# A change to a kernel

A Trainium2 kernel in raw Bass. Each change is traced through the code before it is run; then its result is given, and at the end why.

## The inputs

From the reference program:

~~~python
kernel_name = 'mk_adaln_d1_jaxref_r8_f4a0f6'
~~~

The reference program's inputs, by name, type and shape:

~~~text
L0_attn_x: float32 [2, 1024, 256]
L0_attn_Wq: float32 [256, 2048]
L0_attn_bq: float32 [2048]
L0_attn_Wk: float32 [256, 2048]
L0_attn_bk: float32 [2048]
L0_attn_Wv: float32 [256, 2048]
L0_attn_bv: float32 [2048]
L0_attn_Wo: float32 [2048, 256]
L0_attn_bo: float32 [256]
L0_ffn_wq_gate: int32 [704, 256]
L0_ffn_s_gate: float32 [704]
L0_ffn_wq_up: int32 [704, 256]
L0_ffn_s_up: float32 [704]
L0_ffn_wq_down: int32 [256, 704]
L0_ffn_s_down: float32 [256]
L0_c: float32 [2, 256]
L0_wmod: float32 [256, 1536]
~~~

## The kernel

This version passes the check below. Parts that the changes do not touch are left out, as marked.

~~~python
from contextlib import ExitStack
import numpy as np
import concourse.bass as bass
from concourse import mybir
F32 = mybir.dt.float32
F32R = mybir.dt.float32r
BF16 = mybir.dt.bfloat16
I32 = mybir.dt.int32
ALU = mybir.AluOpType
ACT = mybir.ActivationFunctionType
AX = mybir.AxisListType.X
P = 128
BATCH, SEQ, DIM = 2, 1024, 256
HEADS, DH = 16, 128
# ... lines 15 to 17 left out
KT = DIM // P
NQ = SEQ // P
NTT = TOK // P
CH = 512
NCH = TOK // CH
HM = (HID + P - 1) // P
HLAST = HID - (HM - 1) * P
FULL = HM - 1
PAIRS = HEADS // 2
UNITS = 2 * BATCH
# ... lines 28 to 30 left out
SCALE = DH ** -0.5
# ... lines 32 to 34 left out
COL_BQ, COL_BK, COL_BV = 0, HEADS, 2 * HEADS
COL_C = 3 * HEADS
COL_SG = COL_C + BATCH * KT
COL_SU = COL_SG + HM
COL_SD = COL_SU + HM
NCOLS = COL_SD + KT
SROWS = NCOLS - COL_SG
MOD_SA, MOD_CA, MOD_SB, MOD_CB, MOD_GA, MOD_GB = (KT * j for j in range(6))
LATE_PAIRS = [(which, p) for p in range(HM // 2) for which in range(2)]
DOWN_PAIRS = HM // 2
GU = 8
# ... lines 46 to 63 left out
T_GROUPS = [0 if s in SIDE_STEPS else (t + 4) // 4 for s, t in enumerate(ORDER)]
T_UNIT = sum(T_GROUPS)
def first_group(u, step):
    here = T_GROUPS if u != ALL_UNITS - 1 else [(t + 4) // 4 for t in ORDER]
    return sum(here[:step])
# ... lines 69 to 107 stand in the diff
        make:W10- turn:3.1 turn:4.0 make:W11- scores:6 make:D1 turn:5.0 scores:7 make:D2 turn:5.1""",
    SCALAR_PLAN: """out:K0+ exp:7- turn:6.0- exp:0 out:Q0+ turn:7.0- turn:7.1- high:P0- turn:0.0 exp:1 exp:2
        high:P1- turn:1.0 turn:1.1 exp:3 turn:2.0 exp:4 gated:0 out:D0 turn:3.0
        exp:5 turn:3.1 turn:4.0 out:D1 exp:6 turn:5.0 out:D2 turn:5.1""",
    VECTOR_PLAN: """largest:3 max:0 turn:6.0- turn:7.0- turn:7.1- max:1 low:P0- max:2 turn:0.0 moments:0
        low:P1- max:3 sum:W00- turn:1.0 width:X max:4 turn:1.1 turn:2.0 sum:W01- max:5 turn:3.0 sum:W10- turn:3.1 turn:4.0
        sum:W11- max:6 max:7 turn:5.0 turn:5.1"""}
ENDING = {
    TENSOR_PLAN: """turn:6.0- turn:7.0- turn:7.1- make:P0- make:P1- xn2:0 xn2:1 make:W00- make:W01- make:W10- make:W11-
        xn2:2 xn2:3 ffn:0 ffn:1 ffn:2 ffn:3 ffn:4 ffn:5""",
    SCALAR_PLAN: """exp:7- turn:6.0- turn:7.0- turn:7.1- silu_table:0 high:P0- normal:0 normal:1 normal:2 normal:3
        normal:4 normal:5 normal:6 normal:7 high:P1- h2out:0 h2out:1 h2out:2 silu:0 h2out:3 silu:1 gu:0 silu:2 gu:1 silu:3 gu:2
# ... lines 120 to 128 stand in the diff
    plan = last.get(u, {}).get(plan, plan)
    for token in plan.split():
        what, name = token.rstrip("+-").split(":")
        v = u + {"+": 1, "-": -1}.get(token[-1], 0)
        if what == "split":
            which = "QKVO".index(name)
            n = v // UNITS + (which != WO)
            if v % UNITS == (0 if which == WO else 2) and n < PAIRS and v < ALL_UNITS:
                out.append((what, which, n))
        elif name[0] in "LDXB":
            kind = {"L": "late", "D": "down", "X": "width", "B": "bias"}[name[0]]
            out.append((what, v, (kind, int(name[1:] or 0))))
        elif what in ("float", "largest", "moments", "newton", "normal", "ffn", "silu", "gu", "xn", "xout", "xlow",
                      "gates", "bias", "gated", "xn2", "h2out", "silu_table", "mods"):
            out.append((what, v, (int(name),)))
        elif name[0] in "KQ":
# ... lines 145 to 148 left out
        elif what in ("side", "back"):
# ... lines 150 to 165 left out
FIRST_QK = [("qk", 0, 1, 0), ("qk", 0, 0, 0), ("qk", 0, 1, 1), ("qk", 0, 0, 1)]
FIRST_V = [("v", 0, 0), ("v", 0, 1)]
BEFORE_LOOP = FIRST_QK + FIRST_V + [piece for what, _, piece in unit_plan(TENSOR_PLAN, 0) if what == "make"]
PIECES = FIRST_QK + FIRST_V + [piece for u in range(ALL_UNITS + 1) for what, _, piece in unit_plan(TENSOR_PLAN, u)
                               if what == "make"]
PIECE_AT = {piece: n for n, piece in enumerate(PIECES)}
RANK = {piece: sum(other[0] == piece[0] for other in PIECES[:n]) for piece, n in PIECE_AT.items()}
PER_PASS = {"qk": 4 * UNITS, "v": 2 * UNITS, "pv": 2 * UNITS, "wo": 4 * UNITS, "gate": 0, "bias": 0, "late": 0, "down": 0, "width": 0}
PIECES_PER_PASS = sum(PER_PASS.values())
class Span:
# ... lines 176 to 180 left out
    def count(self, n, per_round):
        return n if self.i is None else self.i * per_round + (n - per_round)
    def pieces(self, piece):
        return self.count(PIECE_AT[piece] + 1, PIECES_PER_PASS)
    def rank(self, piece, more=0):
        return self.count(RANK[piece] + more, PER_PASS[piece[0]])
    def bank(self, piece):
        return PIECE_AT[piece] % 2
    def before(self, piece):
        n = PIECE_AT[piece]
        return PIECES[n - 2] if n >= 2 else None
    def tiles(self, u, step):
        return self.count(u * NQ + step, TILES)
    def passes(self, n):
# ... lines 195 to 200 stand in the diff
        return self.count((u + 1) * each, UNITS * each)
def unit_batch(u):
    return u // 2 % BATCH
def build(nc, x, wq, bq, wk, bk, wv, bv, wo, bo, wq_gate, s_gate, wq_up, s_up, wq_down, s_down, c, wmod,
          cos, sin, out):
    with ExitStack() as ctx:
        def sem(name):
            return ctx.enter_context(nc.semaphore(name))
        base = (nc.sbuf_base + 31) // 32 * 32
        KB = 1024
        A_HTH, A_HTL, A_Y = 0, 16 * KB, 32 * KB
        A_QK, A_V, A_PT = 48 * KB, 80 * KB, 112 * KB
        A_W, A_ROPE, A_RAW, A_P, A_SMALL = 148 * KB, 172 * KB, 188 * KB, 194 * KB, 194 * KB + 512 * P_BLOCKS
# ... lines 214 to 216 left out
        def at(name, offset, shape, dt):
            return nc.alloc_sbuf_tensor_at(name, shape, dt, offset=base + offset)
# ... lines 219 to 221 left out
            small_at[0] += (size + 31) // 32 * 32
            return t
        hT_hi = at("hT_hi", A_HTH, [P, KT, TOK], F32R)
        hT_lo = at("hT_lo", A_HTL, [P, KT, TOK], F32R)
# ... lines 226 to 231 stand in the diff
        pT_lo = at("pT_lo", A_PT + 18 * KB, [P, NQ + 1, CH], F32R)
        w_hi = at("w_hi", A_W, [P, 3, KT, 2 * DH], F32R)
        w_lo = at("w_lo", A_W + 6 * KB, [P, 3, KT, 2 * DH], F32R)
        wo_hi = at("wo_hi", A_WO, [P, 2, DIM], F32R)
        wo_lo = at("wo_lo", A_WO + 2 * KB, [P, 2, DIM], F32R)
        o_hi = at("o_hi", A_O, [P, 2, CH], F32R)
        o_lo = at("o_lo", A_O + 4 * KB, [P, 2, CH], F32R)
        cos_sb = at("cos_sb", A_ROPE, [P, SEQ], F32)
        sin_sb = at("sin_sb", A_ROPE + 4 * KB, [P, SEQ], F32)
        straight = at("straight", A_ROPE + 8 * KB, [P, 2, CH], F32)
        swapped = at("swapped", A_ROPE + 12 * KB, [P, 2, CH], F32)
# ... lines 243 to 250 left out
        cols = small("cols", [P, NCOLS], F32)
        bq_s = small("bq_s", [P, HEADS], F32)
# ... lines 253 to 310 left out
        largest = small("largest", [P, 7], F32)
# ... lines 312 to 318 left out
        ps_r = ctx.enter_context(nc.psum_tensor("ps_r", [P, 2, CH], F32))
# ... lines 320 to 330 left out
        raw_ready = [sem(f"raw_{x}_ready") for x in ("wq", "wk", "wv", "wo")]
# ... lines 332 to 337 left out
        mod_ready = sem("mod_ready")
# ... lines 339 to 349 left out
        w_hi_ready = [sem(f"{x}_hi_ready") for x in ("wq", "wk", "wv", "wo")]
        w_ready = [sem(f"{x}_ready") for x in ("wq", "wk", "wv", "wo")]
        scores_ready = sem("scores_ready")
        max_ready = sem("max_ready")
        exp_ready = sem("exp_ready")
# ... lines 355 to 360 stand in the diff
        side_hi_ready = {t: sem(f"side_hi_ready{t}") for t in SIDE}
        side_ready = {t: sem(f"side_ready{t}") for t in SIDE}
        piece_made = sem("piece_made")
        y_added = sem("y_added")
        straight_ready = sem("straight_ready")
        swapped_ready = [sem(f"swapped_ready{n}") for n in range(2)]
        first_swapped = [sem(f"first_swapped{n}") for n in range(4)]
        rotated = sem("rotated")
        qk_sum = sem("qk_sum")
        qk_hi_ready = sem("qk_hi_ready")
        qk_ready = sem("qk_ready")
# ... lines 372 to 416 left out
        w_buffers = [(w_raw[:, j, :, :], w_hi[:, j, :, :], w_lo[:, j, :, :]) for j in range(3)]
# ... lines 418 to 428 left out
        def rope_buffers(piece):
            return (straight_b, swapped_b) if piece in FIRST_QK[2:] else (straight, swapped)
# ... lines 431 to 454 left out
        def _(sp):
            def load_w(j, n):
# ... lines 457 to 460 left out
                sp.dma_start(w_buffers[j][0], src).then_inc(raw_ready[j], 16)
            def load_x(n):
                sp.dma_start(x_in[:, 4 * n:4 * n + 4, :], x_t[:, 4 * n:4 * n + 4, :]).then_inc(x_ready[n], 16)
            def load_mod(j, part, done):
                sp.dma_start(wmod_a[:, :, j, :], wmod_t[:, :, part, :]).then_inc(done, 16)
            sp.dma_start(c_rows[:, :], c.rearrange("b (k p) -> (b k) p", p=P)).then_inc(c_ready, 16)
# ... lines 467 to 477 left out
            sp.dma_start(cos_sb[:, :], cos).then_inc(tables_ready, 16)
            sp.dma_start(sin_sb[:, :], sin).then_inc(tables_ready, 16)
# ... lines 480 to 482 left out
            for j, part in enumerate((2, 5)):
                sp.dma_start(wmod_g[:, :, j, :], wmod_t[:, :, part, :]).then_inc(wmod_b_ready, 16)
            sp.wait_ge(zeroed, 1)
            for src, r0 in ((s_gate, 0), (s_up, HM)):
                sp.dma_start(s_rows[r0:r0 + HM - 1, :], src[0:(HM - 1) * P].rearrange("(m p) -> m p", p=P))\
                    .then_inc(s_rows_ready, 16)
                sp.dma_start(s_rows[r0 + HM - 1:r0 + HM, 0:HLAST],
                             src[(HM - 1) * P:HID].rearrange("(a p) -> a p", a=1)).then_inc(s_rows_ready, 16)
            sp.dma_start(s_rows[2 * HM:SROWS, :], s_down.rearrange("(k p) -> k p", p=P)).then_inc(s_rows_ready, 16)
            def swap_halves(ps, piece):
# ... lines 493 to 498 stand in the diff
                        .then_inc(first_swapped[RANK[piece]] if piece in FIRST_QK else swapped_ready[q], 16)
            def move_squares(ps, u, step):
                t = ORDER[step]
                sp.wait_ge(squares_ready, ps.sides(u, step, 1))
                sp.dma_start(side_out[SIDE.index(t)], squares[:, 0:(t + 1) * P]).then_inc(side_written[t], 16)
            def move_back(ps, u, step):
                t = ORDER[step]
                sp.wait_ge(side_written[t], ps.units_done(u, 16))
                dst = side_p[SIDE_SLOT[t]][:, 0:(t + 1) * P].rearrange("p (i f) -> p i f", i=P // SQUARE)
                src = side_out[SIDE.index(t)].rearrange("(i p) (j f) -> j p i f", p=SQUARE, j=P // SQUARE)
                for j in range(P // SQUARE):
                    sp.dma_start(dst[j * SQUARE:j * SQUARE + SQUARE, :, :], src[j]).then_inc(side_landed[t], 16)
            def run(ps):
                for u in ps.units:
# ... lines 513 to 520 left out
                    if n < PAIRS and u % UNITS == 1:
                        for j, shared in ((WK, WK), (WQ, WQ), (WV, WO)):
                            sp.wait_ge(w_ready[shared], ps.passes(n))
                            load_w(j, ps.passes(n))
                    if n < PAIRS and u % UNITS == 2:
                        sp.wait_ge(w_ready[WV], ps.passes(n + 1))
# ... lines 527 to 531 left out
            sp.dma_start(wo_all[:, :, :], wo_t).then_inc(wo_all_ready, 16)
            sp.wait_ge(w_ready[WV], 1)
# ... lines 534 to 537 left out
            sp.wait_ge(piece_made, PIECE_AT[("qk", ALL_UNITS - 3, 0, 1)] + 1)
            for n, src in enumerate((wq_gate, wq_up)):
                sp.dma_start(int_main[n][:, :, :], src[0:4 * P, :].rearrange("(m p) d -> p m d", p=P))\
                    .then_inc(ints_ready[n], 16)
                sp.dma_start(int_rest[:, n, 0, :], src[4 * P:5 * P, :]).then_inc(ints_ready[2], 16)
                sp.dma_start(int_rest[0:HLAST, n, 1, :], src[5 * P:HID, :]).then_inc(ints_ready[2], 16)
            run(Span(ALL_UNITS - 3, ALL_UNITS - 2))
            for j in range(4):
                sp.wait_ge(w_ready[j], PAIRS)
            down_src = wq_down.rearrange("(k p) h -> p k h", p=P)
            sp.dma_start(int_down[:, :, 0:HID], down_src).then_inc(ints_ready[3], 16)
            sp.dma_start(int_down[:, :, HID:HM * P], down_src[:, :, FULL * P:HID]).then_inc(ints_ready[3], 16)
            run(Span(ALL_UNITS - 2, ALL_UNITS - 1))
            def load_x2(n):
                sp.dma_start(x2[:, 4 * n:4 * n + 4, :], x_t[:, 4 * n:4 * n + 4, :]).then_inc(x2_in_ready[n], 16)
            sp.wait_ge(scores_ready, (ALL_UNITS - 1) * NQ)
            load_x2(0)
            load_x2(1)
            sp.wait_ge(scores_ready, ALL_UNITS * NQ)
            load_x2(2)
            load_x2(3)
            for first, size in OUT_TILES:
                sp.wait_ge(out_ready, first + size)
                sp.dma_start(out_t[:, first:first + size, :], y[:, first:first + size, :]).then_inc(stored, 16)
            sp.wait_ge(stored, 16 * len(OUT_TILES))
        @block.gpsimd
        def _(pool):
            pool.memset(s_rows[:, :], 0.0).then_inc(zeroed, 1)
            pool.memset(largest[:, :], 0.0).then_inc(largest_cleared, 1)
# ... lines 567 to 570 left out
                               pattern=[[-1, P]], channel_multiplier=1).then_inc(consts_ready, 1)
            pool.affine_select(out=mask_wide[:, SEQ - P:SEQ], in_=mask_wide[:, SEQ - P:SEQ], compare_op=ALU.is_ge,
                               fill=MASKED, base=0, pattern=[[-1, P]], channel_multiplier=1).then_inc(mask_ready, 1)
            def w_low(j, n):
                raw, hi, lo = w_buffers[j]
# ... lines 576 to 594 stand in the diff
                    pool.wait_ge(hT_ready, GROUPS4)
                pool.wait_ge(side_hi_ready[t], ps.units_done(u))
                pool.tensor_tensor(turned_at(t, 0, t + 1)(pT_lo).rearrange("p k (i c) -> p k i c", c=SQUARE), from_squares(side_p[SIDE_SLOT[t]], t)[:, t::-1, :, :],
# ... lines 598 to 604 stand in the diff
                buf = rope_buffers(piece)[1][:, n % 2, :]
                pool.wait_ge(first_swapped[n], 32)
                pool.tensor_tensor(buf, buf, sin_sb[:, piece[3] * CH:piece[3] * CH + CH], ALU.mult).then_inc(rotated, 1)
            def run(ps):
                for what, x, piece in ps.work(POOL_PLAN):
                    if what == "rotate":
                        rotate(ps, piece)
                    elif what == "low":
                        qk_low(ps, piece)
                    elif what == "side":
# ... lines 615 to 628 left out
            def add_rows(n, chain):
# ... lines 630 to 632 left out
                pool.tensor_tensor(x2[part], x2[part], y[part], ALU.add).then_inc(x2_ready, 1)
            def gate_wo():
                hi, lo = wo_hi[:, 1, :], wo_lo[:, 1, :]
                pool.wait_ge(piece_made, PIECE_AT[("wo", ALL_UNITS - 3, 1, 1)] + 1)
                pool.tensor_tensor(gated[:, :], hi.bitcast(F32), lo.bitcast(F32), ALU.add).then_inc(pool_chain, 1)
                pool.wait_ge(pool_chain, 5)
                pool.tensor_tensor(gated[:, :], gated[:, :], g_row[0][:, 1, :], ALU.mult).then_inc(gated_ready, 1)
            def gate_wo_low():
                pool.wait_ge(gated_hi_ready, 1)
                pool.tensor_tensor(wo_lo[:, 1, :], gated[:, :], wo_hi[:, 1, :].bitcast(F32), ALU.subtract).then_inc(wo_gated, 1)
# ... lines 643 to 658 left out
            def h2_low(n):
                pool.wait_ge(h2_hi_ready, n + 1)
                part = (slice(None), n % KT, slice(n // KT * CH, n // KT * CH + CH))
                pool.tensor_tensor(hT_lo[part], h2_at(n), hT_hi[part].bitcast(F32), ALU.subtract).then_inc(h2_ready, 1)
# ... lines 663 to 676 left out
            for n in range(NCH * HM - 2):
# ... lines 678 to 683 left out
                low = gu_lo[:, n % GU, :]
                if size == HLAST:
                    low = gu_hi[HLAST:P, n % GU, :]
                    pool.wait_ge(gu_split, n)
                pool.tensor_tensor(low, gu_at(n, size), gu_hi[0:size, n % GU, :].bitcast(F32), ALU.subtract)\
                    .then_inc(gu_split, 1)
                if size == HLAST:
                    pool.wait_ge(gu_split, n + 1)
        @block.scalar
# ... lines 693 to 710 stand in the diff
                                     ps_r[:, ps.bank(piece), :].rearrange("p (b n) -> p b n", b=BATCH), ACT.Copy)\
                    .then_inc(g_ready, 1)
            def qk_high(ps, piece):
# ... lines 714 to 720 stand in the diff
                nc.scalar.activation(v_hi[:, pb % BATCH, 2 * j:2 * j + 2, :],
                                     ps_r[:, ps.bank(piece), :].rearrange("p (t n) -> p t n", t=2),
                                     ACT.Copy).then_inc(v_hi_ready, 1)
            def o_high(ps, piece):
                act.wait_ge(piece_made, ps.pieces(piece))
                nc.scalar.activation(o_hi[:, piece[2], :], ps_r[:, ps.bank(piece), :], ACT.Copy).then_inc(o_hi_ready, 1)
            def col_out(first, size, n, src):
                act.wait_ge(cols_turned, n)
                nc.scalar.activation(cols[:, first:first + size], src[:, 0:size], ACT.Copy).then_inc(cols_ready, 1)
            def mod_out(n, src):
                first, last = ((MOD_SA, MOD_SB), (MOD_SB, MOD_GB + KT))[n]
                nc.scalar.activation(mod[:, first:last, :], src[:, 0:(last - first) * BATCH].rearrange("p (j b) -> p j b", b=BATCH),
                                     ACT.Copy).then_inc(mod_ready, 1)
# ... lines 734 to 745 left out
            def h_out(n):
# ... lines 747 to 752 left out
                nc.scalar.activation(hT_hi[:, k, n // KT * CH:n // KT * CH + CH], src, ACT.Identity, bias=shift,
                                     scale=gain).then_inc(hhi_ready, 1)
            col_out(COL_C, BATCH * KT, 1, ps_s[:, 0, COLS_BANK[0]:SEQ])
            act.wait_ge(cols_ready, 1)
            nc.scalar.activation(tanh_c[:, :], cols[:, COL_C:COL_SG], ACT.Tanh, scale=0.5).then_inc(tanh_ready, 1)
# ... lines 758 to 792 left out
            def turn_out(ps, u, step, j):
                k0, k1 = groups_of(ORDER[step])[j]
                act.wait_ge(turned, ps.groups(u, step, j + 1))
                nc.scalar.activation(
                    turned_at(ORDER[step], k0, k1)(pT_hi),
                    ps_t[:, (first_group(u, step) + j) % 2, 0:(k1 - k0) * P].rearrange("p (k q) -> p k q", q=P),
                    ACT.Copy).then_inc(pT_hi_ready, 1)
# ... lines 800 to 833 left out
            def down_out(ps, piece):
                n, bank = piece[1], ps.bank(piece)
# ... lines 836 to 838 left out
            def normal(t):
                act.wait_ge(rstd2_ready, t // 8 + 1)
                nc.scalar.activation(xn2[t // 4][:, t % 4, :], x2[:, t, :], ACT.Identity, bias=shift_x2[:, t:t + 1],
                                     scale=rstd[:, t:t + 1]).then_inc(xn2_ready, 1)
            def h2_parts(n, src):
# ... lines 844 to 846 left out
                nc.scalar.activation(hT_hi[:, k, n // KT * CH:n // KT * CH + CH], src, ACT.Identity, bias=shift,
                                     scale=gain).then_inc(h2_hi_ready, 1)
# ... lines 849 to 853 left out
            def gate_silu(n):
# ... lines 855 to 859 left out
                nc.scalar.activation(silu_g[0:size, n % 2, :], ps_s[0:size, n % 2, 0:CH], ACT.Silu,
                                     scale=cols[0:size, COL_SG + m:COL_SG + m + 1])\
# ... lines 862 to 876 left out
            def do(ps, what, x, piece):
# ... lines 878 to 899 left out
                elif what == "gated":
                    act.wait_ge(gated_ready, 1)
                    nc.scalar.activation(wo_hi[:, 1, :], gated[:, :], ACT.Copy).then_inc(gated_hi_ready, 1)
# ... lines 903 to 926 left out
        def _(dve):
# ... lines 928 to 943 left out
            def spreads(last, tiles):
# ... lines 945 to 949 left out
                nc.vector.tensor_scalar(var[:, part], mv[:, part, 1], EPS, None, ALU.add).then_inc(var_ready, 1)
# ... lines 951 to 967 left out
            nc.vector.tensor_scalar(silu_c[:, :], silu_c[:, :], 0.5, None, ALU.mult).then_inc(silu_ready, 1)
            norm(x_in, lambda t: xn[:, t, :], range(NTT // 2), lambda n: dve.wait_ge(x_ready[n], 16), xn_ready)
            def gains(n):
                part = (slice(None), slice((MOD_CA, MOD_CB)[n], (MOD_CA, MOD_CB)[n] + KT), slice(None))
                dve.wait_ge(mod_ready, n + 1)
                nc.vector.tensor_scalar(mod[part], mod[part], 1.0, None, ALU.add).then_inc(gain_ready, 1)
            gains(0)
            dve.wait_ge(cols_ready, 2)
            nc.vector.tensor_scalar(bq_s[:, :], cols[:, COL_BQ:COL_BQ + HEADS], SCALE, None, ALU.mult).then_inc(bq_ready, 1)
            def h_low(n):
                dve.wait_ge(hhi_ready, n + 1)
# ... lines 979 to 984 stand in the diff
                    dve.wait_ge(x_ready[2 + n // 2], 16)
                    for t in range(NTT // 2 + 2 * n, NTT // 2 + 2 * n + 4):
                        last = nc.vector.bn_stats(bn[:, t, :], x_in[:, t, :])
                h_low(n)
            spreads(last, range(NTT // 2, NTT))
            reciprocal_roots(range(NTT // 2, NTT))
            nc.vector.scalar_tensor_tensor(shift_x2[:, late], mv[:, late, 0], -1.0, rstd[:, late], ALU.mult, ALU.mult)\
                .then_inc(shift_ready, 1)
            def qk_add(ps, piece):
                q = RANK[piece] % 2
# ... lines 995 to 1000 stand in the diff
                part = (slice(None), pb % BATCH, slice(2 * j, 2 * j + 2), slice(None))
                nc.vector.tensor_tensor(v_lo[part], ps_r[:, ps.bank(piece), :].rearrange("p (t n) -> p t n", t=2),
                                        v_hi[part].bitcast(F32), ALU.subtract).then_inc(v_ready, 1)
            def o_low(ps, piece):
                chunk = piece[2]
                dve.wait_ge(o_hi_ready, ps.rank(piece, 1))
                nc.vector.tensor_tensor(o_lo[:, chunk, :], ps_r[:, ps.bank(piece), :], o_hi[:, chunk, :].bitcast(F32),
                                        ALU.subtract).then_inc(o_ready, 1)
            def cosine(n):
                buf = rope_buffers(FIRST_QK[n])[0][:, n % 2, :]
                dve.wait_ge(first_swapped[n], 32)
                link(nc.vector.tensor_tensor(buf, buf, cos_sb[:, FIRST_QK[n][3] * CH:FIRST_QK[n][3] * CH + CH], ALU.mult))
            def first_low(n):
                _, unit, which, chunk = FIRST_QK[n]
                dve.wait_ge(qk_hi_ready, n + 1)
                hi, lo = qk_at(unit % 2, which, chunk * CH, CH)
                nc.vector.tensor_tensor(lo, rope_buffers(FIRST_QK[n])[0][:, n % 2, :], hi.bitcast(F32), ALU.subtract)\
                    .then_inc(qk_ready, 1)
# ... lines 1019 to 1037 left out
            def bias_row(ps, piece):
# ... lines 1039 to 1046 left out
            def gate_columns():
                gains(1)
                dve.wait_ge(cols_ready, 3)
                gates, scaled = mod[:, MOD_GA:MOD_GB + KT, :], mod[:, MOD_GB:MOD_GB + KT, :]
# ... lines 1051 to 1054 left out
                nc.vector.tensor_tensor(scaled, scaled, cols[:, COL_SD:COL_SD + KT, None].broadcast_to([P, KT, BATCH]),
                                        ALU.mult).then_inc(gates_ready, 1)
            def turn_low(ps, u, step, j):
# ... lines 1058 to 1062 left out
                nc.vector.tensor_tensor(
                    turned_at(t, k0, k1)(pT_lo),
                    ps_t[:, (first_group(u, step) + j) % 2, 0:(k1 - k0) * P].rearrange("p (k q) -> p k q", q=P),
                    turned_at(t, k0, k1)(pT_hi).bitcast(F32), ALU.subtract).then_inc(pT_ready, 1)
# ... lines 1067 to 1079 left out
            def wo_add(ps, piece):
                _, u, chunk, j = piece
# ... lines 1082 to 1088 left out
                total = y
                if u == ALL_UNITS - 1:
                    dve.wait_ge(x2_ready, 3 + chunk)
                    total = x2
# ... lines 1093 to 1133 left out
            def weights_max(which):
# ... lines 1135 to 1143 left out
                else:
                    link(nc.vector.tensor_reduce(largest[:, 6:7], f_down[:, :, :].rearrange("p k h -> p (k h)"), AX, ALU.max,
                                                 apply_absolute_value=True))
                    nc.vector.tensor_reduce(largest_of[:, :], largest[:, :], AX, ALU.max).then_inc(largest_ready, 1)
# ... lines 1148 to 1164 left out
            def do(ps, what, x, piece):
# ... lines 1166 to 1177 left out
                elif what == "width":
                    weights_width(ps, piece)
                elif what == "ffn":
                    gate_times_up(*piece)
                elif what == "xlow":
# ... lines 1183 to 1190 stand in the diff
            run(Span(0, 1))
            with dve.Fori(0, LAST) as i:
                run(Span(1, 1 + UNITS, i))
            run(Span(1 + LAST * UNITS, ALL_UNITS + 1))
            def finish(first, size, src):
                part = (slice(None), slice(first, first + size), slice(None))
                link(nc.vector.tensor_tensor(src, src, g_row[1][:, first // NQ, None, :].broadcast_to([P, size, DIM]), ALU.mult))
                ins = nc.vector.tensor_tensor(y[part], src, x2[part], ALU.add)
# ... lines 1199 to 1210 left out
            nc.vector.tensor_tensor(gu_lo[:, (last - 1) % GU, :], gu_at(last - 1, P),
                                    gu_hi[:, (last - 1) % GU, :].bitcast(F32), ALU.subtract).then_inc(gu_split, 1)
            dve.wait_ge(gu_hi_ready, last + 1)
            dve.wait_ge(gu_split, last)
            nc.vector.tensor_tensor(gu_hi[HLAST:P, last % GU, :], gu_at(last, HLAST),
                                    gu_hi[0:HLAST, last % GU, :].bitcast(F32), ALU.subtract).then_inc(gu_split, 1)
# ... lines 1217 to 1220 left out
        def _(pe):
# ... lines 1222 to 1230 left out
                    return nc.tensor.matmul(out, slo, mhi, start=False, stop=last)
                return nc.tensor.matmul(out, shi, mlo, start=False, stop=last)
            def wait_bank(ps, piece):
                old = ps.before(piece)
# ... lines 1235 to 1241 stand in the diff
                    pe.wait_ge(o_ready, ps.rank(old, 1))
                elif old[0] == "gate":
                    pe.wait_ge(g_ready, ps.rank(old, 1))
                elif old[0] == "late":
                    pe.wait_ge(late_full, old[1] + 1)
                elif old[0] == "down":
                    pe.wait_ge(down_full, old[1] + 1)
                elif old[0] == "width":
                    pe.wait_ge(wide_ready, 1)
                elif old[0] == "bias":
                    pe.wait_ge(attn_bias_ready, old[1] + 1)
                else:
                    pe.wait_ge(y_added, ps.rank(old, 2))
# ... lines 1255 to 1258 left out
            def make(ps, piece):
                wait_bank(ps, piece)
                dst = ps_r[:, ps.bank(piece), :]
                if piece[0] == "qk":
                    _, u, which, chunk = piece
                    if u % UNITS == 0 and chunk == 0:
                        pe.wait_ge(w_ready[which], ps.passes(u // UNITS + 1))
# ... lines 1266 to 1268 left out
                elif piece[0] == "v":
                    _, pb, j = piece
                    if pb == 1:
                        pe.wait_ge(hT_ready, GROUPS4 // 2 + KT * (j // 2 + 1))
                    if pb % BATCH == 0 and j == 0:
                        pe.wait_ge(w_ready[WV], ps.passes(pb // BATCH + 1))
# ... lines 1275 to 1279 left out
                elif piece[0] == "pv":
                    _, u, chunk = piece
                    b, d0 = unit_batch(u), u % 2 * DH
                    if u % 2 == 0 and chunk == 0:
                        pe.wait_ge(v_ready, ps.rank(("v", u // 2, 3), 1))
# ... lines 1285 to 1304 left out
                elif piece[0] == "down":
                    pe.wait_ge(wf_ready[3], 1)
                    for m in (2 * piece[1], 2 * piece[1] + 1):
                        for k in range(KT):
                            at_ = m % 2 * DIM + k * P
# ... lines 1310 to 1326 left out
                else:
                    _, u, chunk, j = piece
# ... lines 1329 to 1340 left out
            def scores(ps, u, step):
# ... lines 1342 to 1354 left out
            def turn(ps, u, step, j):
# ... lines 1356 to 1359 left out
                bank = (first_group(u, step) + j) % 2
# ... lines 1361 to 1364 left out
                for k in range(k0, k1):
                    at_ = (k if t < 4 else k0 + k1 - 1 - k) - k0
# ... lines 1367 to 1372 left out
            def modulation(n, dst):
                for j in ((0, 1), (2, 3, 4, 5))[n]:
                    for k in range(KT):
                        for kk in range(KT):
                            at_ = (KT * (j - 2 * n) + k) * BATCH
# ... lines 1378 to 1461 left out
            def down_part(out, t, chunk, m, wide_weights):
                slot, at_ = (chunk * HM + m) % GU, t * P
                hi, lo = gu_hi[:, slot, at_:at_ + P], gu_lo[:, slot, at_:at_ + P]
# ... lines 1465 to 1495 left out
            def gate_up_part(dst, chunk, k, weights, wide_weights):
                hi, lo = h_at(k, chunk * CH, CH)
# ... lines 1498 to 1533 left out
def rotary_tables():
    inv_freq = np.float32(1.0) / (10000.0 ** (np.arange(0, DH, 2) / DH)).astype(np.float32)
    freqs = np.arange(SEQ, dtype=np.float32)[None, :] * inv_freq[:, None]
    cos = np.cos(freqs.astype(np.float64)).astype(np.float32)
# ... lines 1538 to 1542 left out
def kernel(**inputs):
# ... lines 1544 to 1547 left out
    cos, sin = rotary_tables()
# ... lines 1549 to 1556 left out
~~~

## The check

Each version is built for the chip and then run in the instruction-level simulator with its race detector on. The run must end, and the outputs must be finite and agree with the reference within bounds. A version can fail by a data race, a semaphore race, a deadlock, NaN or inf, wrong values, a read of memory that it has not written, or a refusal by the build. The simulator fills memory that was never written with NaN and refuses most reads of bytes that still belong to an earlier tile.

## Change 1, to the kernel above

~~~diff
--- before.py
+++ after.py
@@ -69,39 +69,37 @@
 T_TOTAL = (ALL_UNITS - 1) * T_UNIT + first_group(ALL_UNITS - 1, NQ)
 WQ, WK, WV, WO = range(4)
 TENSOR_PLAN = """make:K0+ make:Q0+ scores:0 turn:6.0- turn:7.0- scores:1 scores:2 turn:7.1- make:P0- turn:0.0
-        make:P1- scores:3 make:W00- make:K1+ scores:4 make:W01- turn:2.0 make:Q1+
-        make:W10- scores:5 make:W11- make:V0 turn:4.0 scores:6 make:V1 turn:5.0 scores:7
-        turn:5.1"""
-SCALAR_PLAN = """out:K0+ exp:7- turn:6.0- exp:0 split:V out:Q0+ turn:7.0- turn:7.1- high:P0- turn:0.0 exp:1 exp:2
-        high:P1- high:K0+ high:Q0+ exp:3 out:K1+ split:K turn:2.0 exp:4 out:Q1+
-        split:Q side:1 exp:5 turn:4.0 high:V0 high:K1+ high:V1 turn:5.0 exp:6 split:O side:3 turn:5.1 high:Q1+"""
-VECTOR_PLAN = """max:0 turn:6.0- turn:7.0- turn:7.1- max:1 low:P0- add:K0+ max:2 side:1 turn:0.0 add:Q0+ low:P1- max:3
-        sum:W00- max:4 sum:W01- turn:2.0 sum:W10- side:3 max:5 sum:W11- add:K1+
-        turn:4.0 max:6 low:V0 add:Q1+ low:V1 max:7 turn:5.0 turn:5.1"""
-POOL_PLAN = """rotate:K0+ split:V rotate:Q0+ low:K0+ low:Q0+ rotate:K1+ split:K rotate:Q1+ split:Q low:K1+ side:1 low:Q1+
+        make:K1+ scores:3 make:Q1+ scores:4 make:P1- make:W00- turn:2.0 scores:5 make:W01- make:W10- turn:4.0 make:V0
+        scores:6 make:W11- make:V1 turn:5.0 scores:7 turn:5.1"""
+SCALAR_PLAN = """out:K0+ exp:7- out:Q0+ turn:6.0- exp:0 turn:7.0- turn:7.1- split:V exp:1 exp:2 high:P0- turn:0.0
+        high:K0+ out:K1+ high:Q0+ out:Q1+ exp:3 split:K exp:4 split:Q high:K1+ high:P1- turn:2.0 high:Q1+
+        side:1 exp:5 turn:4.0 high:V0 side:3 exp:6 split:O high:V1 turn:5.0 turn:5.1"""
+VECTOR_PLAN = """cos:K0+ cos:Q0+ max:0 turn:6.0- max:1 turn:7.0- max:2 turn:7.1- low:P0- side:1 turn:0.0 cos:K1+ max:3
+        cos:Q1+ max:4 side:3 low:P1- sum:W00- turn:2.0 max:5 split:Q sum:W01- sum:W10- turn:4.0 low:V0 max:6 sum:W11- low:V1
+        max:7 turn:5.0 turn:5.1"""
+POOL_PLAN = """rotate:K0+ rotate:Q0+ low:K0+ low:Q0+ split:V rotate:K1+ rotate:Q1+ split:K low:K1+ low:Q1+ side:1
         side:3 split:O"""
-SYNC_PLAN = """swap:K0+ swap:Q0+ side:1 back:1 swap:K1+ swap:Q1+ side:3 back:3"""
+SYNC_PLAN = """swap:K0+ swap:Q0+ side:1 swap:K1+ swap:Q1+ back:1 side:3 back:3"""
 PLANS_0 = {
     TENSOR_PLAN: """make:P0- make:P1- mods:1 scores:0 xn:4 make:K0+ xn:5 scores:1 make:Q0+ xn:6 xn:7 scores:2 scores:3
         make:B0 turn:0.0 make:B1 scores:4 make:K1+ turn:2.0 scores:5 make:Q1+ make:V0
         turn:4.0 scores:6 make:V1 turn:5.0 scores:7 turn:5.1""",
     SCALAR_PLAN: """exp:0 out:K0+ xout:4 xout:5 exp:1 out:Q0+ xout:6 xout:7 exp:2 turn:0.0 exp:3 high:K0+ high:Q0+
         side:1 exp:4 out:K1+ turn:2.0 out:Q1+ exp:5 turn:4.0 high:V0 high:V1 high:K1+ turn:5.0 exp:6 split:O side:3 turn:5.1 high:Q1+""",
-    VECTOR_PLAN: """max:0 max:1 xlow:4 xlow:5 max:2 side:1 max:3 add:K0+ xlow:6 xlow:7 turn:0.0 sum:B0 add:Q0+ sum:B1
-        max:4 gates:0 turn:2.0 side:3 max:5
-        turn:4.0 max:6 low:V0 add:K1+ low:V1 max:7 turn:5.0 add:Q1+ turn:5.1""",
-    POOL_PLAN: """rotate:K0+ rotate:Q0+ low:K0+ low:Q0+ rotate:K1+ rotate:Q1+ low:K1+ side:1 low:Q1+ side:3 bias:0 split:O"""}
+    VECTOR_PLAN: """max:0 cos:K0+ max:1 xlow:4 cos:Q0+ xlow:5 max:2 side:1 max:3 xlow:6 xlow:7 turn:0.0 sum:B0 sum:B1
+        max:4 gates:0 cos:K1+ turn:2.0 side:3 max:5 cos:Q1+
+        turn:4.0 max:6 low:V0 low:V1 max:7 turn:5.0 turn:5.1""",
+    POOL_PLAN: """rotate:K0+ rotate:Q0+ low:K0+ low:Q0+ rotate:K1+ rotate:Q1+ low:K1+ low:Q1+ side:1 side:3 bias:0 split:O"""}
 PLANS_30 = {
     TENSOR_PLAN: """make:K0+ make:Q0+ scores:0 turn:6.0- turn:7.0- scores:1 scores:2 turn:7.1- make:P0- turn:0.0
-        make:P1- scores:3 make:W00- make:K1+ scores:4 make:W01- turn:2.0 make:Q1+
-        make:W10- scores:5 make:W11- make:L0 make:L1 turn:4.0 scores:6 make:L2 make:L3 turn:5.0 scores:7
-        make:L4 turn:5.1 make:L5""",
-    SCALAR_PLAN: """out:K0+ exp:7- turn:6.0- exp:0 out:Q0+ turn:7.0- turn:7.1- float:3 high:P0- turn:0.0 exp:1 exp:2
-        high:P1- high:K0+ high:Q0+ exp:3 out:K1+ turn:2.0 exp:4 out:Q1+
-        side:1 exp:5 out:L0 turn:4.0 out:L1 high:K1+ out:L2 turn:5.0 out:L3 exp:6 side:3 turn:5.1 out:L4 high:Q1+ out:L5""",
-    VECTOR_PLAN: """largest:0 max:0 turn:6.0- turn:7.0- turn:7.1- max:1 low:P0- add:K0+ max:2 side:1 turn:0.0 add:Q0+ largest:1
-        low:P1- max:3 sum:W00- max:4 sum:W01- turn:2.0 sum:W10- side:3 max:5 sum:W11- add:K1+
-        turn:4.0 max:6 largest:2 add:Q1+ max:7 turn:5.0 turn:5.1"""}
+        make:K1+ scores:3 make:Q1+ scores:4 make:P1- make:W00- turn:2.0 scores:5 make:W01- make:W10- turn:4.0 make:L0 make:W11-
+        make:L1 scores:6 make:L2 make:L3 turn:5.0 scores:7 make:L4 turn:5.1 make:L5""",
+    SCALAR_PLAN: """out:K0+ exp:7- out:Q0+ turn:6.0- exp:0 turn:7.0- turn:7.1- float:3 exp:1 exp:2 high:P0- turn:0.0
+        high:K0+ out:K1+ high:Q0+ out:Q1+ exp:3 exp:4 high:K1+ high:P1- turn:2.0 high:Q1+
+        side:1 exp:5 turn:4.0 out:L0 out:L1 out:L2 turn:5.0 out:L3 exp:6 side:3 turn:5.1 out:L4 out:L5""",
+    VECTOR_PLAN: """cos:K0+ cos:Q0+ largest:0 max:0 turn:6.0- max:1 turn:7.0- max:2 turn:7.1- low:P0- side:1 turn:0.0 cos:K1+ max:3
+        cos:Q1+ max:4 side:3 low:P1- sum:W00- turn:2.0 max:5 sum:W01- sum:W10- largest:1 turn:4.0 max:6 sum:W11- largest:2 max:7
+        turn:5.0 turn:5.1"""}
 PLANS_31 = {
     TENSOR_PLAN: """make:K0+ make:Q0+ scores:0 turn:6.0- turn:7.0- scores:1 scores:2 turn:7.1- make:P0- turn:0.0
         make:P1- scores:3 turn:1.0 make:W00- make:X scores:4 turn:1.1 turn:2.0 make:W01- scores:5 make:D0 turn:3.0
@@ -120,9 +118,9 @@
         silu:4 gu:3 silu:5 gu:4""",
     VECTOR_PLAN: """turn:6.0- turn:7.0- turn:7.1- moments:1 newton:0 low:P0- low:P1- sum:W00- sum:W01-
         sum:W10- sum:W11- moments:2 ffn:0 ffn:1 moments:3 ffn:2 newton:2 ffn:3 ffn:4 ffn:5"""}
-UNIT_29 = {SCALAR_PLAN: """out:K0+ exp:7- turn:6.0- exp:0 out:Q0+ turn:7.0- turn:7.1- high:P0- turn:0.0 exp:1 float:0 exp:2
-        high:P1- high:K0+ high:Q0+ exp:3 float:1 out:K1+ turn:2.0 exp:4 out:Q1+ float:2
-        side:1 exp:5 turn:4.0 high:V0 high:K1+ high:V1 turn:5.0 exp:6 side:3 turn:5.1 high:Q1+"""}
+UNIT_29 = {SCALAR_PLAN: """out:K0+ exp:7- out:Q0+ turn:6.0- exp:0 turn:7.0- turn:7.1- exp:1 exp:2 high:P0- turn:0.0
+        high:K0+ out:K1+ high:Q0+ out:Q1+ exp:3 float:0 exp:4 high:K1+ high:P1- turn:2.0 float:1 high:Q1+
+        side:1 exp:5 turn:4.0 high:V0 float:2 side:3 exp:6 high:V1 turn:5.0 turn:5.1"""}
 def unit_plan(plan, u):
     out = []
     last = {0: PLANS_0, ALL_UNITS - 3: UNIT_29, ALL_UNITS - 2: PLANS_30, ALL_UNITS - 1: PLANS_31, ALL_UNITS: ENDING}
@@ -195,6 +193,10 @@
         return self.count(n, 1)
     def groups(self, u, step, more=0):
         return self.count(u * T_UNIT + first_group(u, step) + more, UNITS * T_UNIT)
+    def swaps(self, piece, earlier=0):
+        return self.count((RANK[piece] - 4 - earlier) // 2 * 32 + 32, PER_PASS["qk"] // 2 * 32)
+    def cosines(self, piece):
+        return self.count(RANK[piece] - 3, PER_PASS["qk"])
     def sides(self, u, step, more=0):
         return self.count(u * N_SIDE + sum(s < step for s in SIDE_STEPS) + more, UNITS * N_SIDE)
     def units_done(self, u, each=1):
@@ -226,6 +228,7 @@
         y = at("y", A_Y, [P, NTT, DIM], F32)
         qk_hi = at("qk_hi", A_QK, [P, 2, 2, SEQ], F32R)
         qk_lo = at("qk_lo", A_QK + 16 * KB, [P, 2, 2, SEQ], F32R)
+        qk_cos = at("qk_cos", A_QK + 16 * KB, [P, 2, 2, SEQ], F32)
         v_hi = at("v_hi", A_V, [P, BATCH, NQ, 2 * DH], F32R)
         v_lo = at("v_lo", A_V + 16 * KB, [P, BATCH, NQ, 2 * DH], F32R)
         pT_hi = at("pT_hi", A_PT, [P, NQ + 1, CH], F32R)
@@ -355,6 +358,7 @@
         turned = sem("turned")
         pT_hi_ready = sem("pT_hi_ready")
         pT_ready = sem("pT_ready")
+        cos_ready = sem("cos_ready")
         squares_ready = sem("squares_ready")
         side_written = {t: sem(f"side_written{t}") for t in SIDE}
         side_landed = {t: sem(f"side_landed{t}") for t in SIDE}
@@ -493,6 +497,9 @@
                 q = RANK[piece] % 2
                 src, dst = rope_buffers(piece)
                 sp.wait_ge(straight_ready, ps.rank(piece, 1))
+                if RANK[piece] >= 6:
+                    sp.nop(nofuse=True)
+                    sp.wait_ge(qk_ready, ps.rank(piece, -1))
                 half = DH // 2
                 for a, b in ((0, half), (half, 0)):
                     sp.dma_start(dst[a:a + half, q, :], src[b:b + half, q, :])\
@@ -576,19 +583,19 @@
                 pool.wait_ge(w_hi_ready[j], n + 1)
                 pool.tensor_tensor(lo, raw, hi.bitcast(F32), ALU.subtract).then_inc(w_ready[j], 1)
             def rotate(ps, piece):
-                q, chunk = RANK[piece] % 2, piece[3]
-                pool.wait_ge(swapped_ready[q], ps.count((RANK[piece] - 4) // 2 * 32 + 32, PER_PASS["qk"] // 2 * 32))
-                cs = slice(chunk * CH, chunk * CH + CH)
-                pool.tensor_tensor(swapped[:, q, :], swapped[:, q, :], sin_sb[:, cs], ALU.mult)
-                pool.tensor_tensor(straight[:, q, :], straight[:, q, :], cos_sb[:, cs], ALU.mult).then_inc(rotated, 1)
+                _, unit, which, chunk = piece
+                q = RANK[piece] % 2
+                pool.wait_ge(swapped_ready[q], ps.swaps(piece))
+                at_ = slice(chunk * CH, chunk * CH + CH)
+                pool.tensor_tensor(swapped[:, q, :], swapped[:, q, :], sin_sb[:, at_], ALU.mult).then_inc(rotated, 1)
+                pool.wait_ge(cos_ready, ps.cosines(piece))
+                pool.wait_ge(rotated, ps.rank(piece, 1))
+                pool.tensor_tensor(swapped[:, q, :], swapped[:, q, :], qk_cos[:, unit % 2, which, at_], ALU.add).then_inc(qk_sum, 1)
             def qk_low(ps, piece):
                 _, unit, which, chunk = piece
-                if piece == ("qk", 1, 1, 0):
-                    pool.wait_ge(mod_ready, 2)
                 pool.wait_ge(qk_hi_ready, ps.rank(piece, 1))
                 hi, lo = qk_at(unit % 2, which, chunk * CH, CH)
-                pool.tensor_tensor(lo, rope_buffers(piece)[0][:, RANK[piece] % 2, :], hi.bitcast(F32), ALU.subtract)\
-                    .then_inc(qk_ready, 1)
+                pool.tensor_tensor(lo, swapped[:, RANK[piece] % 2, :], hi.bitcast(F32), ALU.subtract).then_inc(qk_ready, 1)
             def side_low(ps, u, step):
                 t = ORDER[step]
                 if u == 0:
@@ -598,7 +605,6 @@
                                    turned_at(t, 0, t + 1)(pT_hi).bitcast(F32).rearrange("p k (i c) -> p k i c", c=SQUARE),
                                    ALU.subtract).then_inc(side_ready[t], 1)
             w_low(WK, 0)
-            w_low(WQ, 0)
             w_low(WV, 0)
             pool.wait_ge(tables_ready, 32)
             for n, piece in enumerate(FIRST_QK):
@@ -693,18 +699,20 @@
         def _(act):
             def w_high(j):
                 raw, hi, _ = w_buffers[j]
-                nc.scalar.activation(hi, raw, ACT.Copy).then_inc(w_hi_ready[j], 1)
+                nc.scalar.activation(hi, raw, ACT.Copy, scale=SCALE if j == WQ else 1.0).then_inc(w_hi_ready[j], 1)
             def qk_out(ps, piece):
                 _, unit, which, _ = piece
                 q = RANK[piece] % 2
                 act.wait_ge(piece_made, ps.pieces(piece))
-                if RANK[piece] >= 4:
+                if RANK[piece] >= 6:
+                    act.wait_ge(swapped_ready[q], ps.swaps(piece, 2))
+                elif RANK[piece] >= 4:
                     act.wait_ge(qk_ready, ps.rank(piece, -1))
                 act.nop(nofuse=True)
                 head = ps.count(unit // UNITS * 2 + unit % 2, 2)
                 bias = (bq_s if which == 0 else cols[:, COL_BK:COL_BK + HEADS])[:, bass.ds(head, 1)]
-                nc.scalar.activation(rope_buffers(piece)[0][:, q, :], ps_r[:, ps.bank(piece), :], ACT.Identity, bias=bias,
-                                     scale=SCALE if which == 0 else 1.0).then_inc(straight_ready, 1)
+                nc.scalar.activation(rope_buffers(piece)[0][:, q, :], ps_r[:, ps.bank(piece), :], ACT.Identity, bias=bias)\
+                    .then_inc(straight_ready, 1)
             def gate_out(ps, piece):
                 act.wait_ge(piece_made, ps.pieces(piece))
                 nc.scalar.activation(g_row[piece[1]][:, :, :],
@@ -714,7 +722,8 @@
                 _, unit, which, chunk = piece
                 act.wait_ge(qk_sum, ps.rank(piece, 1))
                 hi, _ = qk_at(unit % 2, which, chunk * CH, CH)
-                nc.scalar.activation(hi, rope_buffers(piece)[0][:, RANK[piece] % 2, :], ACT.Copy).then_inc(qk_hi_ready, 1)
+                total = rope_buffers(piece)[0] if piece in FIRST_QK else swapped
+                nc.scalar.activation(hi, total[:, RANK[piece] % 2, :], ACT.Copy).then_inc(qk_hi_ready, 1)
             def v_high(ps, piece):
                 _, pb, j = piece
                 act.wait_ge(piece_made, ps.pieces(piece))
@@ -979,6 +988,11 @@
                 part = (slice(None), n % KT, slice(n // KT * CH, n // KT * CH + CH))
                 nc.vector.tensor_tensor(hT_lo[part], h32[:, n % 4, :], hT_hi[part].bitcast(F32), ALU.subtract)\
                     .then_inc(hT_ready, 1)
+            def wq_low(n):
+                raw, hi, lo = w_buffers[WQ]
+                dve.wait_ge(w_hi_ready[WQ], n + 1)
+                nc.vector.scalar_tensor_tensor(lo, raw, SCALE, hi.bitcast(F32), ALU.mult, ALU.subtract).then_inc(w_ready[WQ], 1)
+            wq_low(0)
             late = slice(NTT // 2, NTT)
             for n in range(GROUPS4 // 2):
                 if n in (0, 2):
@@ -995,6 +1009,17 @@
                 here, there = rope_buffers(piece)
                 dve.wait_ge(rotated, ps.rank(piece, 1))
                 nc.vector.tensor_tensor(here[:, q, :], here[:, q, :], there[:, q, :], ALU.add).then_inc(qk_sum, 1)
+            def qk_cosine(ps, piece):
+                _, unit, which, chunk = piece
+                if unit == 1:
+                    dve.wait_ge(mod_ready, 2)
+                dve.wait_ge(straight_ready, ps.rank(piece, 1))
+                dve.nop(nofuse=True)
+                head = ps.count(unit // UNITS * 2 + unit % 2, 2)
+                bias = (bq_s if which == 0 else cols[:, COL_BK:COL_BK + HEADS])[:, bass.ds(head, 1)]
+                at_ = slice(chunk * CH, chunk * CH + CH)
+                nc.vector.scalar_tensor_tensor(qk_cos[:, unit % 2, which, at_], ps_r[:, ps.bank(piece), :], bias, cos_sb[:, at_],
+                                               ALU.add, ALU.mult).then_inc(cos_ready, 1)
             def v_low(ps, piece):
                 _, pb, j = piece
                 dve.wait_ge(v_hi_ready, ps.rank(piece, 1))
@@ -1183,8 +1208,10 @@
                     h_low(*piece)
                 elif what == "gates":
                     gate_columns()
+                elif what == "split":
+                    wq_low(ps.passes(piece))
                 else:
-                    {"qk": qk_add, "v": v_low, "pv": o_low, "wo": wo_add, "bias": bias_row}[piece[0]](ps, piece)
+                    {"qk": qk_cosine, "v": v_low, "pv": o_low, "wo": wo_add, "bias": bias_row}[piece[0]](ps, piece)
             def run(ps):
                 for work in ps.work(VECTOR_PLAN):
                     do(ps, *work)
@@ -1235,7 +1262,10 @@
                 if old is None:
                     return
                 if old[0] == "qk":
-                    pe.wait_ge(straight_ready, ps.rank(old, 1))
+                    if old in FIRST_QK:
+                        pe.wait_ge(straight_ready, ps.rank(old, 1))
+                    else:
+                        pe.wait_ge(cos_ready, ps.cosines(old))
                 elif old[0] == "v":
                     pe.wait_ge(v_ready, ps.rank(old, 1))
                 elif old[0] == "pv":
~~~

### Trace

1. The diff, in order.
- The plan strings are reordered. In an ordinary unit, `make:` becomes K0+, Q0+, P0-, K1+, Q1+, P1-, W00, W01, W10, V0, W11, V1. It was K0+, Q0+, P0-, P1-, W00, K1+, W01, Q1+, W10, W11, V0, V1.
- `PLANS_0` keeps its tensor order. `PLANS_30` interleaves W11 among L0 and L1, and `UNIT_29` changes for the scalar engine.
- `swaps` and `cosines` are new counts.
- `qk_cos` is new, at the address of `qk_lo`, 16 KB, as fp32. `cos_ready` is a new semaphore.
- `swap` gains a `qk_ready` wait.
- Pool `rotate` multiplies by sine and then adds `qk_cos`. `qk_low` reads `swapped`.
- `w_low(WQ, 0)` leaves Pool, and DVE gets `wq_low`.
- `w_high` scales WQ, `qk_out` drops its scale, and its wait changes.
- `qk_high` reads `swapped`. `qk_cosine` reads PSUM and writes `qk_cos`.
- `wait_bank` waits on `cos_ready` for a later qk piece.

2. Values. WQ's high part is rounded from raw·SCALE, and `wq_low` computes raw·SCALE − hi. The Q product is therefore already scaled. `bq_s` carries SCALE, so `psum + bias` matches the old value, for FIRST_QK too. `qk_cosine` computes (psum + bias)·cos, and Pool adds swapped·sin. The operands are one PSUM tensor, one [P,1] scalar and one SBUF tensor on VectorE. One PSUM tensor input is allowed, and Pool touches only SBUF. The arithmetic holds.

3. Counts. The unit-1 ranks are K0=4, Q0=5, K1=6, Q1=7. `cosines` gives 1, 2, 3, 4. `swaps` gives 32, 32, 64, 64. `swaps(piece, 2)` at rank 6 gives 32, which is the rank-4 swap, so `straight[:,0]` is free to rewrite. The rank-6 swap into `swapped[:,0]` waits `qk_ready` ≥ 5, past the rank-4 low. Ranks 4 and 5 are covered through `straight_ready`, because `qk_out` first waits `qk_ready` ≥ 3 or 4. Could a later swap's increments meet an earlier wait? That swap is held behind the low that follows the wait, so they cannot.

4. The `qk_cos` alias. The cosine of unit u+1 overwrites slot (u+1)%2, last read by the scores of unit u−1. `make:K0+` follows those scores on the tensor queue, where matmuls complete in program order, and DVE waits `straight_ready`. Unit 1 also waits `mod_ready` ≥ 2, the wait removed from Pool. Pool's add reads the bytes before its low writes them, through `qk_sum` and `qk_hi_ready`. Scalar and DVE reads of one bank are separated by `straight_ready`. The placement of `mod_out(1)` is left out.

5. Does moving WQ's low half lose an order? Scalar's `split:Q` comes after `out:Q1+`, so unit 3's last Q product is made before hi is rewritten. `wq_low` waits `w_hi_ready[WQ]` ≥ n+1. The tensor side still reads `w_ready[WQ]`.

6. Does the new plan cycle? Q1+ reuses P0's bank and needs `low:P0-`. DVE does that after `max:2`, while Scalar does `high:P0-` after `exp:2`. `swap:K1` needs `low:K0+`, and Scalar has `high:K0+` before `out:K1+`. P1- needs `cos:K1+`, which is before `max:3`. W00 needs `cos:Q1+`, before `max:4`. V0 needs `sum:W01-`, after `max:5` and before `scores:6` is required. In unit 30, L2 needs `sum:W11-`, after `max:6`, and the tensor engine issued `scores:6` first. No cycle shows.

7. `ps_r` bank reuse across the loop edge. `before` is `PIECES[n - 2]`, a build-time piece, while `Fori` emits one body for all passes. The body's first piece is a K0+. The true tenants two places earlier are:
- entering the loop from unit 0: ..., V0, V1, K0+, so the tenant is V0 (`PLANS_0` ends `make:V0 ... make:V1`);
- entering a later pass: ..., V0, W11, V1, K0+, so the tenant is W11.

Before the change every ordinary unit ended W11, V0, V1, so both were V0. Now one emitted wait has to serve two different tenants.

8. Which wait is emitted depends on whether `Span` shifts its units, and its constructor is left out. Both cases are run.
- Shifted by `UNITS`, which fits `i * per_round + (n - per_round)` with i from 0. The body is built from the K0+ of the second pass, whose `before` is W11 with wo rank 15. `ps.rank(old, 2)` is 17, so pass 0 waits `y_added` ≥ 0·16 + 17 − 16 = 1. That says nothing of unit 0's V0, which DVE reads in `v_low` under `v_ready`.
- Not shifted. `before` is V0 and the wait is `v_ready`. In later passes DVE runs `low:V0 max:6 sum:W11-`, so V0's `v_ready` comes ahead of the W11 read of that bank.

9. Does another tensor wait close the first case? After V0 the tensor engine runs `turn:4.0 scores:6 make:V1 turn:5.0 scores:7 turn:5.1` and then K0+. V1's wait is for Q1's cosine. `scores:7` needs its score bank back, which is `exp:5`. `turn:5.1` reuses the bank of `turn:4.0`, which DVE handles before `max:6 low:V0`. None of these follows `low:V0`; the wait bodies of `scores` and `turn` are partly left out, so these are readings of their bank counts. The `w_ready` wait in `make` for a qk piece applies only where `u % UNITS == 0`.

10. The second case under the same test: `turn:4.0` again precedes `sum:W11-`, and `scores:7` needs only `exp:5`. V1's own wait is V0's `v_ready`. Q0+ is sound in both cases, since its earlier tenant is V1 on either entry. Units after the first in the body have matching predecessors.

11. Consequence. K0+ starts writing a `ps_r` bank while VectorE may still read it, with no semaphore between. The Trainium skill's PSUM page says a TensorE write and a VectorE read in one bank and quadrant at once raise a collision, and that the hardware does not arbitrate. The race detector needs only the missing order.

12. Weighing. The rotary rewrite, its alias and the WQ split close on printed lines. The forecast is a data race on the PSUM bank of the loop's first K0+, against `low:V0` or `sum:W11-`. It exists under either reading of `Span`. Wrong numbers could only come after it. The remaining doubt is in the omitted constructor and turn or score waits.

Verdict before the run: it fails with a data race (chance of passing: 13 in 100).

### Result

The version deadlocked.

~~~text
DeadlockException: Deadlock detected!
simulate(): machine quiescent with 7 timeline(s) still parked — deadlock:
  Core 0: ACT waits for SP, SP waits for ACT.
  The program has branches, so an instruction said to be still to come may never run.
  Core 0: ACT is stuck at I-1128 (Activation, kernel.py:814): side_landed7 (Sem154) is 0 and must be >= 64. SP I-204 (DMACopy, kernel.py:517) would add 16, but comes 6 instructions after I-194, where SP is stuck; 27 more instructions would add to it.
  Core 0: SP is stuck at I-194 (EventSemaphore, just before kernel.py:505): straight_ready (Sem162) is 6 and must be >= 7. ACT I-1136 (Activation, kernel.py:714) would add 1, but comes 4 instructions after I-1128, where ACT is stuck; 25 more instructions would add to it.
  Core 0: DVE is stuck at I-2407 (EventSemaphore, just before kernel.py:1021): straight_ready (Sem162) is 6 and must be >= 7. ACT I-1136 (Activation, kernel.py:714) would add 1, but comes 4 instructions after I-1128, where ACT is stuck; 25 more instructions would add to it.
  Core 0: PL is stuck at I-595 (TensorTensor, kernel.py:590): swapped_ready0 (Sem163) is 32 and must be >= 64. SP I-196 (DMACopy, kernel.py:505) would add 16, but comes 1 instruction after I-194, where SP is stuck; 25 more instructions would add to it.
  Core 0: PE is stuck at I-3812 (EventSemaphore, just before kernel.py:1251): cos_ready (Sem150) is 2 and must be >= 3. DVE I-2408 (TensorScalarPtr, kernel.py:1021) would add 1, but comes 1 instruction after I-2407, where DVE is stuck; 25 more instructions would add to it.
~~~

## Trying a fix

ACT waits for `side_landed7` to reach 64, which `back:1` on SP supplies. SP stands before it at `swap:K1+`, waiting for `straight_ready` 7. `FIRST_QK`, K0 and Q0 give 6; the seventh is `out:K1+`, which `PLANS_0` puts after `side:1` on ACT. The diff moved `back:1` behind `swap:K1+ swap:Q1+` in `SYNC_PLAN` but kept the old scalar order for unit 0; the other rewritten scalar plans put both outs before `side:1`. The DVE, PL and PE waits follow. Unit 0 needs the same order. Moving `side:1` behind `out:Q1+` keeps the new `SYNC_PLAN`. Trace steps 7 to 10 also name a real bank fault: inside the loop K0+ follows W11, but on entry V0. Making W11 before V0 gives both entries the tenant V0.

~~~diff
--- before.py
+++ after.py
@@ -70,11 +70,11 @@
 WQ, WK, WV, WO = range(4)
 TENSOR_PLAN = """make:K0+ make:Q0+ scores:0 turn:6.0- turn:7.0- scores:1 scores:2 turn:7.1- make:P0- turn:0.0
-        make:K1+ scores:3 make:Q1+ scores:4 make:P1- make:W00- turn:2.0 scores:5 make:W01- make:W10- turn:4.0 make:V0
-        scores:6 make:W11- make:V1 turn:5.0 scores:7 turn:5.1"""
+        make:K1+ scores:3 make:Q1+ scores:4 make:P1- make:W00- turn:2.0 scores:5 make:W01- make:W10- turn:4.0 make:W11-
+        scores:6 make:V0 make:V1 turn:5.0 scores:7 turn:5.1"""
 SCALAR_PLAN = """out:K0+ exp:7- out:Q0+ turn:6.0- exp:0 turn:7.0- turn:7.1- split:V exp:1 exp:2 high:P0- turn:0.0
         high:K0+ out:K1+ high:Q0+ out:Q1+ exp:3 split:K exp:4 split:Q high:K1+ high:P1- turn:2.0 high:Q1+
         side:1 exp:5 turn:4.0 high:V0 side:3 exp:6 split:O high:V1 turn:5.0 turn:5.1"""
 VECTOR_PLAN = """cos:K0+ cos:Q0+ max:0 turn:6.0- max:1 turn:7.0- max:2 turn:7.1- low:P0- side:1 turn:0.0 cos:K1+ max:3
-        cos:Q1+ max:4 side:3 low:P1- sum:W00- turn:2.0 max:5 split:Q sum:W01- sum:W10- turn:4.0 low:V0 max:6 sum:W11- low:V1
+        cos:Q1+ max:4 side:3 low:P1- sum:W00- turn:2.0 max:5 split:Q sum:W01- sum:W10- turn:4.0 sum:W11- max:6 low:V0 low:V1
         max:7 turn:5.0 turn:5.1"""
 POOL_PLAN = """rotate:K0+ rotate:Q0+ low:K0+ low:Q0+ split:V rotate:K1+ rotate:Q1+ split:K low:K1+ low:Q1+ side:1
@@ -86,5 +86,5 @@
         turn:4.0 scores:6 make:V1 turn:5.0 scores:7 turn:5.1""",
     SCALAR_PLAN: """exp:0 out:K0+ xout:4 xout:5 exp:1 out:Q0+ xout:6 xout:7 exp:2 turn:0.0 exp:3 high:K0+ high:Q0+
-        side:1 exp:4 out:K1+ turn:2.0 out:Q1+ exp:5 turn:4.0 high:V0 high:V1 high:K1+ turn:5.0 exp:6 split:O side:3 turn:5.1 high:Q1+""",
+        exp:4 out:K1+ turn:2.0 out:Q1+ side:1 exp:5 turn:4.0 high:V0 high:V1 high:K1+ turn:5.0 exp:6 split:O side:3 turn:5.1 high:Q1+""",
     VECTOR_PLAN: """max:0 cos:K0+ max:1 xlow:4 cos:Q0+ xlow:5 max:2 side:1 max:3 xlow:6 xlow:7 turn:0.0 sum:B0 sum:B1
         max:4 gates:0 cos:K1+ turn:2.0 side:3 max:5 cos:Q1+
~~~

ACT now issues both outs that SP needs before it waits for `side_landed7`; `make:Q1+` needs only earlier exponentials, so no new ring closes in unit 0. With W11 first, V0 waits for `sum:W10-`, V1 for `sum:W11-`, and K0+ for V0 on every entry. DVE serves them in that order. The remaining risk is a later fault that the deadlock hid, such as an unordered reuse of `swapped`, `qk_cos` or the WQ buffers in the loop. Chance of passing: 66 in 100.

The patched version passed the check.

The run confirms that unit 0 now completes and the check ends clean; the patched version was not run on a chip. The scalar move cures the cycle and keeps `SYNC_PLAN`. The W11 hunk was not tested alone, so "a real bank fault" is firmer than the runs: only the mismatch of tenants is printed, and its race rests on left-out waits. That hunk gives up making V0 ahead of `scores:6`. The try's "needs only earlier exponentials" is too short: by `wait_bank`, `make:Q1+` in unit 0 also waits for `sum:B1` on VectorE, the reader of its bank's earlier tenant. `sum:B1` stands before `max:4` in that plan, so the wait closes no ring with the moved `side:1`.

## Why change 1 failed

The deciding rule is that each stream meets its waits in order, so a cycle between two queues is broken by no timing. It comes from the code and the message. Before the change the same scalar order was safe, because `back:1` stood ahead of `swap:K1+`. A chip would be harmed too: the Trainium skill's page on debugging hangs lists an unsatisfiable set of semaphore waits as a cause of a hang.

The trace in hindsight. Step 6 went wrong. Its "No cycle shows" looked, on SP, only at the wait of `swap:K1` on `low:K0+`, never at `back:1` behind that swap, and it never looked at unit 0. Step 1 had reduced the `SYNC_PLAN` move to "reordered". Printed code pointed to the cycle: `move_back` feeds `side_landed`, and the scalar `side:1` most naturally needs the moved-back squares, though its own wait is left out. In `PLANS_0` it precedes `out:K1+`, whereas the ordinary plan has it after `high:Q1+`.

Steps 7 to 12 named a loop-edge race. The mismatch of tenants, V0 on entry and W11 later, is in the printed plans, and the `count` formula supports the shifted reading. No run reached it with the mismatch in place: the stop is in unit 0. The verdict was right that the version fails, but the failure was a deadlock and not a data race. "Under either reading" claimed too much, since the waits in `scores` and `turn` were not settled.

To carry over. When a step moves within one engine's plan string, pair it with every per-unit override of the other engines' plans, the DMA-issuing stream and the first unit included, and walk the waits of both queues for a cycle.
